# A change to a kernel

A Trainium2 kernel in raw Bass. Each change is traced through the code before it is run; then its result is given, and at the end why.

## The inputs

The reference program's inputs, by name, type and shape:

~~~text
L0_attn_x: float32 [16, 256, 128]
L0_attn_Wq: float32 [128, 1024]
L0_attn_Wkv: float32 [128, 2048]
L0_attn_Wo: float32 [1024, 128]
L0_attn_bo: float32 [128]
L0_ffn_router_W: float32 [128, 15]
L0_ffn_router_b: float32 [15]
L0_ffn_sW1: float32 [128, 128]
L0_ffn_sb1: float32 [128]
L0_ffn_sW2: float32 [128, 128]
L0_ffn_sb2: float32 [128]
L0_ffn_eW1: float32 [15, 128, 128]
L0_ffn_eb1: float32 [15, 128]
L0_ffn_eW2: float32 [15, 128, 128]
L0_ffn_eb2: float32 [15, 128]
L0_c: float32 [16, 128]
L0_wmod: float32 [128, 768]
L1_attn_w_qs: float32 [128, 1024]
L1_attn_w_ks: float32 [128, 1024]
L1_attn_w_vs: float32 [128, 1024]
L1_attn_w_rel_pos_k: float32 [192, 1024]
L1_attn_rel_embed_bias: float32 [1, 8, 1, 128]
L1_attn_rel_pos_bias: float32 [1, 8, 1, 128]
L1_attn_w_out: float32 [1024, 128]
L1_attn_b_out: float32 [128]
L1_ffn_w12: float32 [8, 512, 128]
L1_ffn_w3: float32 [8, 128, 256]
L1_ffn_gate_w: float32 [8, 128]
L1_c: float32 [16, 128]
L1_wmod: float32 [128, 768]
L2_attn_Wqkv: float32 [128, 384]
L2_attn_Wproj: float32 [128, 128]
L2_ffn_gate_w1: float32 [128, 128]
L2_ffn_gate_b1: float32 [128]
L2_ffn_gate_w2: float32 [8, 128]
L2_ffn_gate_b2: float32 [8]
L2_ffn_W1: float32 [512, 128]
L2_ffn_b1: float32 [512]
L2_ffn_W2: float32 [128, 512]
L2_ffn_b2: float32 [128]
L2_ffn_TW1: float32 [8, 512, 128]
L2_ffn_Tb1: float32 [8, 512]
L2_ffn_TW2: float32 [8, 128, 512]
L2_ffn_Tb2: float32 [8, 128]
L2_c: float32 [16, 128]
L2_wmod: float32 [128, 768]
L3_attn_W_q: float32 [128, 128]
L3_attn_W_k: float32 [128, 128]
L3_attn_W_v: float32 [128, 128]
L3_attn_W_o: float32 [128, 128]
L3_ffn_router_w: float32 [128, 8]
L3_ffn_w_gate: float32 [8, 128, 64]
L3_ffn_w_up: float32 [8, 128, 64]
L3_ffn_w_down: float32 [8, 64, 128]
L3_ffn_ws_gate: float32 [128, 128]
L3_ffn_ws_up: float32 [128, 128]
L3_ffn_ws_down: float32 [128, 128]
L3_c: float32 [16, 128]
L3_wmod: float32 [128, 768]
~~~

## The kernel

This version passes the check below. Parts that the changes do not touch are left out, as marked.

~~~python
import math
from contextlib import ExitStack
import numpy as np
import concourse.bass as bass
from concourse import mybir
F32 = mybir.dt.float32
BF16 = mybir.dt.bfloat16
F32R = mybir.dt.float32r
ALU = mybir.AluOpType
ACT = mybir.ActivationFunctionType
AX_X = mybir.AxisListType.X
NB = 16
T = 256
P = 128
NT = T // P
# ... lines 16 to 21 left out
        self.item = base + s // per
        self.count = base * per + s
        self.p = s % per
    def shift(self, by):
        return Step(self.base, self.s + by, self.per)
# ... lines 27 to 29 left out
    def ring(self, n):
        return self.s % n
# ... lines 32 to 39 left out
def wait(eng, sem, step, each=1, extra=0, item=False):
    if not step.real:
        return
    n = (step.item if item else step.count) * each + each - extra
    eng.wait_ge(sem, n)
# ... lines 45 to 56 left out
class Norms:
    def __init__(self, nc, ctx):
        def sb(name, shape):
            return ctx.enter_context(nc.sbuf_tensor(name, shape, F32))
        self.x = sb("x", [P, NB, NT, P])
        self.stats = sb("row_stats", [P, NB, NT, 6])
# ... lines 63 to 68 left out
        self.xn = sb("xn", [P, NT, P])
        self.delta = sb("delta", [P, NT, P])
        self.hT = sb("hT", [P, 2, T])
        self.hT2 = ctx.enter_context(nc.sbuf_tensor("hT2", [P, 2, 2, T], F32R))
def matmul3(pe, out, left, right, start=True, stop=True):
    pe.matmul(out, left[0], right[0], start=start, stop=False, skip_group_check=True)
    pe.matmul(out, left[0], right[1], start=False, stop=False, skip_group_check=True)
    return pe.matmul(out, left[1], right[0], start=False, stop=stop, skip_group_check=True)
def cut_hT(act, n, at, ready, rounded):
    wait(act, ready, at, item=True)
    r = at.s // at.per % 2
    act.copy(n.hT2[:, r, 0, :], n.hT[:, r, :]).then_inc(rounded, 1)
def cut_hT_rest(pool, n, at, rounded, rest_ready):
    wait(pool, rounded, at, item=True)
    r = at.s // at.per % 2
    pool.tensor_tensor(n.hT2[:, r, 1, :], n.hT[:, r, :], n.hT2[:, r, 0, :], ALU.subtract).then_inc(rest_ready, 1)
def var_of_rows(dve, n, chain, var_ready):
    s = n.stats
    dve.tensor_tensor(n.mean[:], s[:, :, :, 1], s[:, :, :, 4], ALU.add)
    dve.tensor_tensor(n.half_gap[:], s[:, :, :, 1], s[:, :, :, 4], ALU.subtract)
    dve.tensor_tensor(n.m2[:], s[:, :, :, 2], s[:, :, :, 5], ALU.add).then_inc(chain, 1)
    dve.wait_ge(chain, 1)
    dve.tensor_scalar(n.mean[:], n.mean[:], 0.5, None, ALU.mult)
    dve.tensor_scalar(n.m2[:], n.m2[:], 1.0 / P, LN_EPS, ALU.mult, ALU.add)
    dve.scalar_tensor_tensor(out=n.half_gap[:], in0=n.half_gap[:], scalar=0.25, in1=n.half_gap[:],
                             op0=ALU.mult, op1=ALU.mult).then_inc(chain, 1)
    dve.wait_ge(chain, 2)
    dve.tensor_tensor(n.var[:], n.m2[:], n.half_gap[:], ALU.add).then_inc(var_ready, 1)
# ... lines 97 to 103 left out
def normalise(dve, n, at, xn_used, xn_ready):
    wait(dve, xn_used, at.shift(-at.per), item=True)
    for t in range(NT):
        k = dve.tensor_scalar(n.xn[:, t, :], n.x[:, at.item, t, :], n.mean[:, at.item, t:t + 1],
                              n.rstd[:, at.item, t:t + 1], ALU.subtract, ALU.mult)
    k.then_inc(xn_ready, 1)
def add_residual(dve, n, at, y, gate, bias, chain, per_item, parts, chain0=2):
    k = at.item * per_item + chain0
    biased = 0 if bias is None else 1
    if "bias" in parts and biased:
        dve.tensor_tensor(n.delta[:], y, bias, ALU.add).then_inc(chain, 1)
    if "gate" in parts:
        if biased:
            dve.wait_ge(chain, k + 1)
        g = gate[:, at.item, :].unsqueeze(1).to_broadcast([P, NT, P])
        dve.tensor_tensor(n.delta[:], n.delta[:] if biased else y, g, ALU.mult).then_inc(chain, 1)
    if "add" in parts:
        dve.wait_ge(chain, k + biased + 1)
        dve.tensor_tensor(n.x[:, at.item, :, :], n.x[:, at.item, :, :], n.delta[:], ALU.add).then_inc(chain, 1)
    if "stats" in parts:
        dve.wait_ge(chain, k + biased + 2)
        for t in range(NT):
            i = dve.bn_stats(n.stats[:, at.item, t, :], n.x[:, at.item, t, :])
        return i
ALL_PARTS = ("bias", "gate", "add", "stats")
def prologue(nc, d, k, first):
    with ExitStack() as ctx:
# ... lines 131 to 141 left out
        with nc.Block() as block:
            @block.sync
            def _(sp):
# ... lines 145 to 149 left out
                sp.dma_start(k.ident[:], d["ident"]).then_inc(sems["consts_in"], 16)
# ... lines 151 to 180 left out
            def _(dve):
# ... lines 182 to 184 left out
                dve.tensor_scalar(k.mod[:, :, 1, :], m[:, :, 1, :], 1.0, None, ALU.add)
# ... lines 186 to 191 left out
                dve.scalar_tensor_tensor(out=gates[:], in0=sign[:], scalar=-1.0, in1=mag[:],
                                         op0=ALU.add, op1=ALU.mult).then_inc(sems["gates"], 1)
                dve.wait_ge(sems["consts_in"], 32)
                dve.tensor_copy(k.ident_bf[:], k.ident[:])
                dve.tensor_copy(k.causal_bf[:], maskf[:])
                for b in range(NB):
                    if b % 4 == 0:
                        dve.wait_ge(sems["x_in"], 4 * b + 16)
                    for t in range(NT):
                        dve.bn_stats(n.stats[:, b, t, :], n.x[:, b, t, :])
def load_gate(sp, k, phase):
    sp.dma_start(k.gate[phase % 2][:], k.gates_dram[:, phase, :].partition_broadcast(P)).then_inc(k.gate_in[phase], 16)
def load_weights(sp, nc, k, d, phase):
    at = 0
# ... lines 206 to 211 left out
    at, views = 0, {}
# ... lines 213 to 227 left out
WEIGHTS = [
    [("wqT0", (16, P), 64), ("wkT0", (16, P), 64), ("wv0", (1024,), P), ("wo0", (8, P), P), ("bo0", (P,), P)],
# ... lines 230 to 236 left out
     ("gb2", (8,), P)],
    ROPE_WEIGHTS[1],
    [("gu", (5, 2, P), P), ("down", (4, 2 * P), P), ("shared", (P,), P), ("rw3", (8,), P)],
]
def causal_transposes(pe, pT, p, ident):
    for block in range(3):
        mm = pe.transpose(pT[:, block * P:(block + 1) * P], p[:, block * P:(block + 1) * P], ident)
    return mm
def modulated(act, k, phase, at, ps, hT, sem):
    act.activation(hT, ps, ACT.Identity, scale=k.mod[:, phase, 1, bass.ds(at.item, 1)],
                   bias=k.mod[:, phase, 0, bass.ds(at.item, 1)]).then_inc(sem, 1)
def attention0(nc, d, k):
    phase, PER = 0, 8
    n = k.norms
    w = weights(k, phase)
    EPS = 1e-8
    C = 3 * P
    with ExitStack() as ctx:
        def sb(name, shape):
            return ctx.enter_context(nc.sbuf_tensor("a0_" + name, shape, F32))
        A = ctx.enter_context(nc.sbuf_tensor("a0_A", [P, 2 * PER, 2, P], F32R))
        xA = ctx.enter_context(nc.sbuf_tensor("a0_xA", [P, 4, 2, T], F32R))
        v = sb("v", [P, 4, NT, P])
        p = sb("p", [P, 2, 2, C])
        pT = sb("pT", [P, 2, 2, C])
        oT = sb("oT", [P, 2, T])
        nmax = sb("nmax", [P, 2, 2, NT])
        sums = sb("sums", [P, 2, 2, NT])
        den = sb("den", [P, 2, 2, NT])
        rec = sb("rec", [P, 2, 2, NT])
        xA_ps = k.banks[0:2]
        s_ps, pT_ps = k.banks[2:4], k.banks[4:6]
        o_ps, y_ps = k.banks[6], k.banks[7]
        names = ("chain", "var", "std", "rstd", "xn", "ht_mm", "ht", "ht_rounded", "ht_cut", "A_mm", "A_rounded", "A_cut",
# ... lines 271 to 277 stand in the diff
            @block.sync
            def _(sp):
                prefetch(sp, nc, k, d, phase)
            @block.gpsimd
            def _(pool):
                def step(at):
                    ni = at.shift(4)
                    if at.p == 4 and ni.real:
                        cut_hT_rest(pool, n, ni, s["ht_rounded"], s["ht_cut"])
                walk(pool, PER, 2, LEAD, LAG, step)
            @block.scalar
            def _(act):
                std_of_rows(act, n, s["var"], s["std"])
                for h in range(2 * PER):
                    act.wait_ge(s["A_mm"], h + 1)
# ... lines 293 to 303 stand in the diff
                            wait(act, s["xA_mm"], nx, 2, 1 - h)
# ... lines 305 to 331 stand in the diff
                pe.wait_ge(k.weights_in[phase], 16 * len(WEIGHTS[phase]))
                for h in range(2 * PER):
                    if h >= 4:
                        pe.wait_ge(s["A_cut"], h - 3)
                    pe.matmul(k.banks[h % 4][:, 0:P], w["wqT0"][:, h, :], w["wkT0"][:, h, :], start=True, stop=True
# ... lines 337 to 343 stand in the diff
                            wait(pe, s["ht_cut"], nx, item=True)
                        for h in range(2):
                            wait(pe, s["xA"], nx.shift(-1), 2, 1 - h)
                            for t in range(NT if h else 0):
                                pe.matmul(xA_ps[1][:, T + t * P:T + (t + 1) * P], n.hT[:, item, t * P:(t + 1) * P],
# ... lines 349 to 363 stand in the diff
                        wait(pe, s["xA"], nx, 2, 1)
# ... lines 365 to 406 stand in the diff
                var_of_rows(dve, n, s["chain"], s["var"])
                rstd_of_rows(dve, n, s["std"], s["rstd"])
                dve.wait_ge(k.weights_in[phase], 16 * len(WEIGHTS[phase]))
                for h in range(2 * PER):
                    dve.wait_ge(s["A_rounded"], h + 1)
                    dve.scalar_tensor_tensor(out=A[:, h, 1, :], in0=k.banks[h % 4][:, 0:P], scalar=64 ** -0.5,
                                             in1=A[:, h, 0, :], op0=ALU.mult, op1=ALU.subtract).then_inc(s["A_cut"], 1)
                dve.wait_ge(k.gate_in[phase], 16)
                def residual(item, *parts):
                    return add_residual(dve, n, item, y_ps[:, 0:T].rearrange("p (t d) -> p t d", t=NT),
# ... lines 417 to 427 stand in the diff
                        r = b1.ring(2)
                        wait(dve, s["exp"], b1, 2)
                        dve.tensor_scalar(den[:, r], sums[:, r], EPS, None, ALU.add).then_inc(s["den"], 1)
                        wait(dve, s["den"], b1)
                        dve.reciprocal(rec[:, r], den[:, r]).then_inc(s["rec"], 1)
                        wait(dve, s["rec"], b1)
                        for h in range(2):
                            for t in range(NT):
# ... lines 436 to 441 stand in the diff
                                wait(dve, s["xA_rounded"], nx, 2, 1)
                            else:
# ... lines 444 to 467 stand in the diff
        load_weights(sp, nc, k, d, phase + 1)
        load_gate(sp, k, phase + 1)
def build(nc, d, out, phases, first=0):
    with ExitStack() as ctx:
        k = Shared()
        k.norms = Norms(nc, ctx)
        k.banks = [ctx.enter_context(nc.psum_tensor(f"bank{i}", [P, 512], F32)) for i in range(8)]
        k.ident = ctx.enter_context(nc.sbuf_tensor("ident", [P, P], F32))
        k.ident_bf = ctx.enter_context(nc.sbuf_tensor("ident_bf", [P, P], BF16))
        k.causal_bf = ctx.enter_context(nc.sbuf_tensor("causal_bf", [P, P], BF16))
        k.spare = ctx.enter_context(nc.sbuf_tensor("spare", [1, 1], F32))[:]
        k.mod = ctx.enter_context(nc.sbuf_tensor("mod", [P, 8, 2, NB], F32))
        k.gate = [ctx.enter_context(nc.sbuf_tensor(f"gate{i}", [P, NB, P], F32)) for i in range(2)]
        k.arena = [ctx.enter_context(nc.sbuf_tensor(f"arena{i}", [P, ARENA[i]], F32)) for i in range(2)]
        k.gates_dram = nc.dram_tensor("gates_dram", (NB, 8, P), F32, kind="Internal").ap()
        k.weights_in = [ctx.enter_context(nc.semaphore(f"weights_in{i}")) for i in range(len(WEIGHTS))]
        k.gate_in = [ctx.enter_context(nc.semaphore(f"gate_in{i}")) for i in range(len(WEIGHTS))]
        stored = ctx.enter_context(nc.semaphore("stored"))
        prologue(nc, d, k, first)
        for f in phases:
            f(nc, d, k)
        with nc.Block() as block:
            @block.sync
            def _(sp):
                for g in range(4):
                    sp.dma_start(out.rearrange("b (t p) d -> p b t d", p=P)[:, 4 * g:4 * g + 4],
                                 k.norms.x[:, 4 * g:4 * g + 4]).then_inc(stored, 16)
                sp.wait_ge(stored, 64)
def start_norms(dve, n, s):
    var_of_rows(dve, n, s["chain"], s["var"])
    rstd_of_rows(dve, n, s["std"], s["rstd"])
def softmax_top(dve, s, spare, at, E, K, r, b, acc_each=1, transposed=True):
    k = at.item * 5
# ... lines 501 to 504 left out
    link(dve.reciprocal(b["rec"][:], b["sums"][:]), 1)
# ... lines 506 to 517 left out
    before = at.shift(-at.per)
    wait(dve, s["acc"], before.shift(-before.p - 1), acc_each)
# ... lines 520 to 522 left out
def router_tiles(nc, ctx, pre, E):
# ... lines 524 to 528 left out
    sb("nmax", NT)
    sb("sums", NT)
# ... lines 531 to 537 left out
def ffn0(nc, d, k):
    phase, PER, E, K = 1, 16, 15, 3
    n = k.norms
    w = weights(k, phase)
    with ExitStack() as ctx:
        def sb(name, shape):
            return ctx.enter_context(nc.sbuf_tensor("f0_" + name, shape, F32))
# ... lines 545 to 548 left out
        h_ps, y_ps = k.banks[0:2], k.banks[2:4]
        ht_ps, rt_ps, cwT_ps = k.banks[4], k.banks[5], k.banks[6]
        names = ("chain", "var", "std", "rstd", "xn", "ht_mm", "ht", "rt_mm", "logits", "nmax", "rexp", "top", "cw",
                 "cwT_mm", "cwT", "h_mm", "hidden", "y_mm", "acc", "res", "pads")
        s = signals(nc, ctx, "f0_", names)
        LAST = PER - 1
        with nc.Block() as block:
# ... lines 556 to 559 left out
            def _(act):
                std_of_rows(act, n, s["var"], s["std"])
                act.wait_ge(k.weights_in[phase], 16 * len(WEIGHTS[phase]))
                def step(at):
                    nx, ni = at.shift(1), at.shift(PER)
                    if nx.real:
                        wait(act, s["h_mm"], nx)
                        wait(act, s["y_mm"], nx.shift(-2))
                        act.activation(hidden[:, nx.ring(2), :], h_ps[nx.ring(2)][:, 0:T], ACT.Relu,
                                       bias=w["e1b"][:, nx.p:nx.p + 1]).then_inc(s["hidden"], 1)
                    r = (at.s // PER + 1) % 2
                    if at.p == 6 and ni.real:
                        wait(act, s["ht_mm"], ni, item=True)
                        wait(act, s["h_mm"], at.shift(-7))
                        modulated(act, k, phase, ni, ht_ps[:, 0:T], n.hT[:, r, :], s["ht"])
                    if at.p == 9 and ni.real:
                        wait(act, s["nmax"], ni, item=True)
                        for t in range(NT):
                            i = act.activation(b["e"][:, t, :], b["logits"][:, t, :], ACT.Exp, bias=b["nmax"][:, t:t + 1],
                                               accum_out=b["sums"][:, t:t + 1])
                        i.then_inc(s["rexp"], 1)
                    if at.p == 13 and ni.real:
                        wait(act, s["cwT_mm"], ni, item=True)
                        wait(act, s["y_mm"], at.shift(-14))
                        act.copy(cwT[:, r, :], cwT_ps[0:16, 0:T]).then_inc(s["cwT"], 1)
                walk(act, PER, 2, 12, 1, step)
            @block.tensor
            def _(pe):
                pe.wait_ge(k.weights_in[phase], 16 * len(WEIGHTS[phase]))
                def step(at):
                    nx, ni = at.shift(1), at.shift(PER)
                    if nx.real:
                        if nx.p == 0:
                            wait(pe, s["ht"], nx, item=True)
                        wait(pe, s["hidden"], nx.shift(-2))
                        pe.matmul(h_ps[nx.ring(2)][:, 0:T], w["e1w"][:, nx.p, :], n.hT[:, nx.s // PER % 2, :],
                                  start=True, stop=True).then_inc(s["h_mm"], 1)
                    r = (at.s // PER + 1) % 2
                    if at.p == 6 and ni.real:
                        wait(pe, s["xn"], ni, item=True)
                        wait(pe, s["ht"], ni.shift(-PER), item=True)
                        for t in range(NT):
                            mm = pe.transpose(ht_ps[:, t * P:(t + 1) * P], n.xn[:, t, :], k.ident[:])
                        mm.then_inc(s["ht_mm"], 1)
                    if at.p == 8 and ni.real:
                        wait(pe, s["ht"], ni, item=True)
                        wait(pe, s["logits"], ni.shift(-PER), item=True)
                        for t in range(NT):
                            mm = pe.matmul(rt_ps[:, t * E:(t + 1) * E], n.hT[:, r, t * P:(t + 1) * P], w["rw"][:],
                                           start=True, stop=True)
                        mm.then_inc(s["rt_mm"], 1)
                    if at.p == 13 and ni.real:
                        wait(pe, s["cw"], ni, item=True)
                        wait(pe, s["cwT"], ni.shift(-PER), item=True)
                        for t in range(NT):
                            mm = pe.transpose(cwT_ps[0:16, t * P:(t + 1) * P], b["cw"][:, r, t, :], k.ident[:])
                        mm.then_inc(s["cwT_mm"], 1)
                    if at.real:
                        wait(pe, s["hidden"], at)
                        wait(pe, s["acc"], at.shift(-2))
                        last = at.p == LAST
                        if last:
                            wait(pe, s["cwT"], at, item=True)
                        for t in range(NT):
                            y = y_ps[at.ring(2)][:, t * P:(t + 1) * P]
                            mm = pe.matmul(y, hidden[:, at.ring(2), t * P:(t + 1) * P], w["e2w"][:, at.p, :],
                                           start=(t == 0), stop=not last, skip_group_check=True)
                            if last:
                                mm = pe.matmul(y, cwT[:, at.s // PER % 2, t * P:(t + 1) * P], w["e2b"][:],
                                               start=False, stop=True, skip_group_check=True)
                        mm.then_inc(s["y_mm"], 1)
                walk(pe, PER, 2, 12, 1, step)
            @block.vector
            def _(dve):
# ... lines 634 to 640 left out
                def step(at):
                    ni = at.shift(PER)
                    r = (at.s // PER + 1) % 2
                    if at.p == 4 and ni.real:
                        normalise(dve, n, ni, s["ht_mm"], s["xn"])
                    if at.p == 9 and ni.real:
                        wait(dve, s["rt_mm"], ni, item=True)
                        dve.tensor_tensor(b["logits"][:], rt_ps[:, 0:NT * E].rearrange("p (t e) -> p t e", t=NT),
                                          w["rb"][:].unsqueeze(1).to_broadcast([P, NT, E]), ALU.add).then_inc(s["logits"], 1)
                        wait(dve, s["logits"], ni, item=True)
                        dve.tensor_reduce(b["nmax"][:], b["logits"][:], AX_X, ALU.max, negate=True).then_inc(s["nmax"], 1)
                    if at.p == 11 and ni.real:
                        softmax_top(dve, s, k.spare, ni, E, K, r, b)
                    if at.real:
                        wait(dve, s["y_mm"], at)
                        wait(dve, s["acc"], at.shift(-1))
                        y, c = y_ps[at.ring(2)], b["cw"][:, at.s // PER % 2]
                        if at.p == 0:
                            wait(dve, s["cw"], at, item=True)
                            wait(dve, s["res"], at.shift(-PER), item=True)
                        if at.p == LAST:
                            dve.tensor_tensor(acc[:], acc[:], y[:, 0:T].rearrange("p (t d) -> p t d", t=NT),
                                              ALU.add).then_inc(s["acc"], 1)
                            wait(dve, s["acc"], at)
                            add_residual(dve, n, at, acc[:], k.gate[phase % 2], None, s["chain"], 2, ALL_PARTS
                                         ).then_inc(s["res"], 1)
# ... lines 667 to 676 left out
def attention1(nc, d, k):
    phase, PER = 2, 8
# ... lines 679 to 683 left out
    with ExitStack() as ctx:
        def sb(name, shape):
            return ctx.enter_context(nc.sbuf_tensor("a1_" + name, shape, F32))
        def cut_sb(name, shape):
            return ctx.enter_context(nc.sbuf_tensor("a1_" + name, shape, F32R))
        A = cut_sb("A", [P, PER, 2, P])
# ... lines 690 to 695 left out
        xA = cut_sb("xA", [P, 2, 2, T])
# ... lines 697 to 700 left out
        pT = sb("pT", [P, 2, NT, T])
        oT = sb("oT", [P, 2, T])
        top = sb("top", [P, 2, NT])
        nmax = sb("nmax", [P, 2, NT])
        sums = sb("sums", [P, 2, NT])
# ... lines 706 to 709 left out
        s_ps, pT_ps, o_ps, y_ps = k.banks[4:8]
# ... lines 711 to 716 left out
        LAST = PER - 1
        LEAD, LAG = 7, 3
        def halves(x, i, first, end):
            return [x[:, i, part, first:end] for part in range(2)]
        with nc.Block() as block:
# ... lines 722 to 749 left out
            def _(act):
                std_of_rows(act, n, s["var"], s["std"])
                def round_R(h):
                    act.wait_ge(s["R_mm"], h + 1)
                    act.copy(R[:, h, 0, :], k.banks[4 + h % 2][:]).then_inc(s["R_rounded"], 1)
# ... lines 755 to 766 left out
                def step(at):
                    n2, b1, b2 = at.shift(2), at.shift(-1), at.shift(-2)
                    if b2.real:
                        wait(act, s["o_mm"], b2)
                        wait(act, s["y_mm"], b2.shift(-2))
                        act.copy(oT[:, b2.ring(2), :], o_ps[:, 0:T]).then_inc(s["oT"], 1)
                    if n2.real:
                        wait(act, s["xA_mm"], n2)
                        wait(act, s["s_mm"], n2.shift(-2))
                        act.activation(xA[:, n2.ring(2), 0, :], qh_ps[:, 0:T], ACT.Identity,
                                       bias=c_col[:, n2.p:n2.p + 1]).then_inc(s["xA_rounded"], 1)
                        wait(act, s["v_mm"], n2)
                        wait(act, s["o_mm"], n2.shift(-4))
                        act.copy(v[:, n2.ring(4)], v_ps[:, 0:T].rearrange("p (t d) -> p t d", t=NT)
                                 ).then_inc(s["v"], 1)
                    if at.p == 3:
                        ni = at.shift(5)
                        if ni.real:
                            wait(act, s["ht_mm"], ni, item=True)
                            modulated(act, k, phase, ni, qh_ps[:, T:2 * T], n.hT[:, ni.s // PER % 2, :], s["ht"])
                            cut_hT(act, n, ni, s["ht"], s["ht_rounded"])
                    if b1.real:
                        wait(act, s["pT_mm"], b1)
                        wait(act, s["o_mm"], b1.shift(-2))
                        act.copy(pT[:, b1.ring(2)], pT_ps[:].rearrange("p (j q) -> p j q", j=NT)
                                 ).then_inc(s["pT"], 1)
                    if at.real:
                        r = at.ring(2)
                        wait(act, s["nmax"], at)
                        wait(act, s["pT_mm"], at.shift(-2))
                        for t in range(NT):
                            i = act.activation(p[:, r, t, :], p[:, r, t, :], ACT.Exp, bias=nmax[:, r, t:t + 1],
                                               accum_out=sums[:, r, t:t + 1])
                        i.then_inc(s["exp"], 1)
                walk(act, PER, 2, LEAD, LAG, step)
            @block.tensor
            def _(pe):
# ... lines 804 to 819 left out
                for h in range(PER):
# ... lines 821 to 830 left out
                    if h == 1:
                        pe.wait_ge(s["bias"], 1)
# ... lines 833 to 842 left out
                def step(at):
# ... lines 844 to 878 left out
                    if b2.real:
                        wait(pe, s["oT"], b2)
                        before = b2.shift(-PER)
                        if b2.p == 0 and before.real:
                            pe.wait_ge(s["chain"], before.item * 3 + 3)
                        for t in range(NT):
                            mm = pe.matmul(y_ps[:, t * P:(t + 1) * P], oT[:, b2.ring(2), t * P:(t + 1) * P],
                                           w["wo1"][:, b2.p, :], start=(b2.p == 0 and t == 0), stop=(b2.p == LAST),
                                           skip_group_check=True)
# ... lines 888 to 905 left out
            def _(dve):
# ... lines 907 to 927 left out
                def residual(item, *parts):
                    return add_residual(dve, n, item, y_ps[:, 0:T].rearrange("p (t d) -> p t d", t=NT),
                                        k.gate[phase % 2], w["bo1"].unsqueeze(1).to_broadcast([P, NT, P]), s["chain"],
                                        3, parts)
                def step(at):
                    n2, b1, b2 = at.shift(2), at.shift(-1), at.shift(-2)
                    ended = b2.real and b2.p == LAST
                    after = at.shift(-3).real and at.p == 2
# ... lines 936 to 966 left out
                        dve.tensor_scalar(nmax[:, r], top[:, r], -1.0, None, ALU.mult).then_inc(s["nmax"], 1)
# ... lines 968 to 981 left out
def ffn1(nc, d, k):
    phase, PER, E = 3, 8, 8
# ... lines 984 to 986 left out
    with ExitStack() as ctx:
        def sb(name, shape):
            return ctx.enter_context(nc.sbuf_tensor("f1_" + name, shape, F32))
# ... lines 990 to 1003 left out
        h1_ps, h2_ps, y_ps = k.banks[0:2], k.banks[2:4], k.banks[4:6]
# ... lines 1005 to 1008 left out
        LAST, LEAD, LAG = PER - 1, 8, 1
        with nc.Block() as block:
# ... lines 1011 to 1042 left out
            def _(pe):
                pe.wait_ge(k.weights_in[phase], 16 * len(WEIGHTS[phase]))
                def step(at):
                    nx, ni = at.shift(1), at.shift(PER)
                    if nx.real:
# ... lines 1048 to 1051 left out
                        hT = [n.hT2[:, nx.s // PER % 2, part, :] for part in range(2)]
# ... lines 1053 to 1163 left out
def rope_attention(nc, d, k, phase):
    PER, H, DH, PARTS = 8, 16, 8, 3
# ... lines 1166 to 1170 left out
    C = 3 * P
    with ExitStack() as ctx:
        def sb(name, shape):
            return ctx.enter_context(nc.sbuf_tensor(f"a{phase}_{name}", shape, F32))
# ... lines 1175 to 1181 left out
        pT = sb("pT", [P, 2, 2, C])
        o = sb("o", [P, T])
        oT = sb("oT", [P, T])
        nmax = sb("nmax", [P, 2, 2, NT])
        sums = sb("sums", [P, 2, NT, H])
# ... lines 1187 to 1190 left out
        misc_ps, o_ps = k.banks[0:2]
        s_ps, pT_ps = (k.banks[2:4], k.banks[4:6]), k.banks[6:8]
# ... lines 1193 to 1197 left out
        LEAD, LAG = 2 * PER - 3, 5
# ... lines 1199 to 1203 left out
        with nc.Block() as block:
# ... lines 1205 to 1252 left out
                        pool.tensor_tensor(oT[:], o[:], scale[:], ALU.mult).then_inc(s["oT"], 1)
                walk(pool, PER, 2, LEAD, LAG, step)
            @block.scalar
            def _(act):
                std_of_rows(act, n, s["var"], s["std"])
                act.wait_ge(s["v0"], 1)
                def step(at):
                    b1, ni, ni2, pi = at.shift(-1), at.shift(PER), at.shift(2 * PER), at.shift(-PER)
                    def exps(h):
                        r, head = at.ring(2), at.p + 8 * h
                        wait(act, s["nmax"], at, 2, 1 - h)
                        for t in range(NT):
                            c = slice(0, P) if t == 0 else slice(P, C)
                            i = act.activation(p[:, r, h, c], s_ps[at.ring(2)][h][:, c], ACT.Exp,
                                               bias=nmax[:, r, h, t:t + 1],
                                               accum_out=sums[:, place(at), t, head:head + 1])
                        i.then_inc(s["exp"], 1)
# ... lines 1270 to 1300 left out
            def _(pe):
# ... lines 1302 to 1307 left out
                def step(at):
# ... lines 1309 to 1313 left out
                    for h in range(2):
# ... lines 1315 to 1318 left out
                        if n1.real:
# ... lines 1320 to 1322 left out
                            pe.matmul(bank[:, 0:P], q[:, 0:P], keys[:, 0:P], start=True, stop=False,
                                      skip_group_check=True)
                            pe.matmul(bank[:, P:C], q[:, P:T], keys, start=False, stop=False,
                                      skip_group_check=True)
# ... lines 1327 to 1330 left out
                    if b2.real:
# ... lines 1332 to 1336 left out
                        for j in range(NT):
                            for h in range(2):
                                head = b2.p + 8 * h
                                g = head // 4 * 32
                                mm = pe.matmul(o_ps[g:g + 32, j * P:T], v[:, place(b2), j, head, :],
                                               pT[:, b2.ring(2), h, 0:T] if j == 0 else pT[:, b2.ring(2), h, T:C],
                                               start=(j == 0 and head % 4 == 0), stop=(j == 1 and head % 4 == 3),
                                               skip_group_check=True)
# ... lines 1345 to 1386 left out
            def _(dve):
# ... lines 1388 to 1396 left out
                def step(at):
                    b1, ni, pi, ni2 = at.shift(-1), at.shift(PER), at.shift(-PER), at.shift(2 * PER)
                    if at.real:
                        for h in range(2):
                            wait(dve, s["s_mm"], at, 2, 1 - h)
                            wait(dve, s["exp"], at.shift(-2), 2)
                            for t in range(NT):
                                i = dve.tensor_reduce(nmax[:, at.ring(2), h, t:t + 1],
                                                      s_ps[at.ring(2)][h][:, 0:P] if t == 0 else s_ps[at.ring(2)][h][:, P:C], AX_X, ALU.max,
                                                      negate=True)
# ... lines 1407 to 1428 left out
                        dve.tensor_copy(pT[:, b1.ring(2), 0, :], pT_ps[0][:, 0:C]).then_inc(s["pT0"], 1)
# ... lines 1430 to 1435 left out
def ffn2(nc, d, k):
    phase, PER, E = 5, 4, 8
    n = k.norms
    w = weights(k, phase)
    with ExitStack() as ctx:
        def sb(name, shape):
            return ctx.enter_context(nc.sbuf_tensor("f2_" + name, shape, F32))
        merged = sb("merged", [P, 2, CAT])
        hT = sb("hT", [P, 4, T])
# ... lines 1445 to 1449 left out
        ht_ps, gh_ps, g_ps, u_ps, y_ps = k.banks[0], k.banks[1], k.banks[2], k.banks[3:5], k.banks[5]
# ... lines 1451 to 1453 left out
        LEAD, LAG = 8, 1
        with nc.Block() as block:
# ... lines 1456 to 1459 left out
            def _(act):
                std_of_rows(act, n, s["var"], s["std"])
                act.wait_ge(k.weights_in[phase], 16 * len(WEIGHTS[phase]))
                def step(at):
                    i2 = at.shift(2 * PER)
                    if at.real:
# ... lines 1466 to 1468 left out
                        act.activation(uT[:, at.ring(2), :], u_ps[at.ring(2)][:, 0:T], ACT.Gelu_apprx_tanh,
                                       bias=merged[:, at.s // PER % 2, c:c + 1]).then_inc(s["u"], 1)
# ... lines 1471 to 1474 left out
                    if at.p == 2 and i2.real:
                        wait(act, s["gh_mm"], i2, item=True)
                        act.activation(gate_hidden[:], gh_ps[:, 0:T], ACT.Relu, bias=w["gb1"][:, 0:1],
                                       accum_out=hidden_sum[:]).then_inc(s["sum"], 1)
# ... lines 1479 to 1550 left out
def ffn3(nc, d, k):
    phase, PER, E, K = 7, 5, 8, 6
    n = k.norms
    w = weights(k, phase)
    with ExitStack() as ctx:
        def sb(name, shape):
            return ctx.enter_context(nc.sbuf_tensor("f3_" + name, shape, F32))
# ... lines 1558 to 1562 left out
        gu_ps, y_ps = k.banks[0:2], k.banks[2:4]
# ... lines 1564 to 1567 left out
        LAST, LEAD, LAG = PER - 1, 5, 2
# ... lines 1569 to 1653 left out
                        dve.tensor_reduce(b["nmax"][:], rt_ps[:, 0:NT * E].rearrange("p (t e) -> p t e", t=NT), AX_X,
                                          ALU.max, negate=True).then_inc(s["nmax"], 1)
# ... lines 1656 to 1777 left out
~~~

## The check

Each version is built for the chip and then run in the instruction-level simulator with its race detector on. The run must end, and the outputs must be finite and agree with the reference within bounds. A version can fail by a data race, a semaphore race, a deadlock, NaN or inf, wrong values, a read of memory that it has not written, or a refusal by the build. The simulator fills memory that was never written with NaN and refuses most reads of bytes that still belong to an earlier tile.

## Change 1, to the kernel above

~~~diff
--- before.py
+++ after.py
@@ -271,7 +271,7 @@
                  "xA_mm", "xA_rounded", "xA", "v", "s_mm",
                  "nmax", "masked", "exp", "den", "rec", "p", "pT_mm", "pT0", "pT1", "o_mm", "oT", "y_mm", "res")
         s = signals(nc, ctx, "a0_", names)
-        LAST, LEAD, LAG = PER - 1, 6, 3
+        LAST, LEAD, LAG = PER - 1, 6, 4
         def halves(x, i, first, end):
             return [x[:, i, part, first:end] for part in range(2)]
         with nc.Block() as block:
@@ -293,11 +293,22 @@
                     act.activation(A[:, h, 0, :], k.banks[h % 4][:, 0:P], ACT.Identity, scale=64 ** -0.5
                                    ).then_inc(s["A_rounded"], 1)
                 def step(at):
-                    nx, b1, b2 = at.shift(1), at.shift(-1), at.shift(-2)
-                    if b2.real:
-                        wait(act, s["o_mm"], b2)
-                        wait(act, s["y_mm"], b2.shift(-2))
-                        act.copy(oT[:, b2.ring(2), :], o_ps[:, 0:T]).then_inc(s["oT"], 1)
+                    nx, b1, b2, b3 = at.shift(1), at.shift(-1), at.shift(-2), at.shift(-3)
+                    def exps(h):
+                        r = at.ring(2)
+                        wait(act, s["nmax"], at, 2, 1 - h)
+                        wait(act, s["masked"], at, 2, 1 - h)
+                        wait(act, s["pT_mm"], at.shift(-2), 2)
+                        act.activation(p[:, r, h, 0:P], s_ps[h][:, 0:P], ACT.Exp,
+                                       bias=nmax[:, r, h, 0:1], accum_out=sums[:, r, h, 0:1])
+                        act.activation(p[:, r, h, P:C], s_ps[h][:, T:2 * T], ACT.Exp,
+                                       bias=nmax[:, r, h, 1:2], accum_out=sums[:, r, h, 1:2]).then_inc(s["exp"], 1)
+                    if b1.real:
+                        wait(act, s["pT_mm"], b1, 2)
+                        wait(act, s["o_mm"], b1.shift(-2))
+                        act.copy(pT[:, b1.ring(2), 1, :], pT_ps[1][:, 0:C]).then_inc(s["pT1"], 1)
+                    if at.real:
+                        exps(0)
                     if nx.real:
                         wait(act, s["s_mm"], nx.shift(-2), 2)
                         for h in range(2):
@@ -305,27 +316,18 @@
                             act.copy(xA[:, 2 * nx.ring(2) + h, 0, :], xA_ps[h][:, 0:T]).then_inc(s["xA_rounded"], 1)
                         wait(act, s["o_mm"], nx.shift(-4))
                         act.copy(v[:, nx.ring(4)], xA_ps[1][:, T:2 * T].rearrange("p (t d) -> p t d", t=NT)).then_inc(s["v"], 1)
+                    if at.real:
+                        exps(1)
+                    if b3.real:
+                        wait(act, s["o_mm"], b3)
+                        wait(act, s["y_mm"], b3.shift(-2))
+                        act.copy(oT[:, b3.ring(2), :], o_ps[:, 0:T]).then_inc(s["oT"], 1)
                     if at.p == 4:
                         ni = at.shift(4)
                         if ni.real:
                             wait(act, s["ht_mm"], ni, item=True)
                             modulated(act, k, phase, ni, xA_ps[0][:, T:2 * T], n.hT[:, ni.s // PER % 2, :], s["ht"])
                             cut_hT(act, n, ni, s["ht"], s["ht_rounded"])
-                    if b1.real:
-                        wait(act, s["pT_mm"], b1, 2)
-                        wait(act, s["o_mm"], b1.shift(-2))
-                        act.copy(pT[:, b1.ring(2), 1, :], pT_ps[1][:, 0:C]).then_inc(s["pT1"], 1)
-                    if at.real:
-                        r = at.ring(2)
-                        for h in range(2):
-                            wait(act, s["nmax"], at, 2, 1 - h)
-                            wait(act, s["masked"], at, 2, 1 - h)
-                            wait(act, s["pT_mm"], at.shift(-2), 2)
-                            act.activation(p[:, r, h, 0:P], s_ps[h][:, 0:P], ACT.Exp,
-                                           bias=nmax[:, r, h, 0:1], accum_out=sums[:, r, h, 0:1])
-                            act.activation(p[:, r, h, P:C], s_ps[h][:, T:2 * T], ACT.Exp,
-                                           bias=nmax[:, r, h, 1:2], accum_out=sums[:, r, h, 1:2]
-                                           ).then_inc(s["exp"], 1)
                 walk(act, PER, 2, LEAD, LAG, step)
             @block.tensor
             def _(pe):
@@ -337,7 +339,29 @@
                               ).then_inc(s["A_mm"], 1)
                 pe.wait_ge(s["A_cut"], 2 * PER)
                 def step(at):
-                    nx, b1, b2 = at.shift(1), at.shift(-1), at.shift(-2)
+                    nx, b1, b2, b3 = at.shift(1), at.shift(-1), at.shift(-2), at.shift(-3)
+                    if at.real:
+                        for h in range(2):
+                            wait(pe, s["xA"], at, 2, 1 - h)
+                            wait(pe, s["exp"], at.shift(-1), 2, 1 - h)
+                            for t in range(NT):
+                                mm = matmul3(pe, s_ps[h][:, t * T:(t + 1) * T],
+                                             halves(xA, 2 * at.ring(2) + h, t * P, (t + 1) * P),
+                                             halves(n.hT2, at.s // PER % 2, 0, T), start=(t == 0))
+                            mm.then_inc(s["s_mm"], 1)
+                    if b1.real:
+                        wait(pe, s["p"], b1)
+                        wait(pe, s["pT0"], b1.shift(-1))
+                        wait(pe, s["pT1"], b1.shift(-1))
+                        for h in range(2):
+                            causal_transposes(pe, pT_ps[h], p[:, b1.ring(2), h, :], k.ident[:]).then_inc(s["pT_mm"], 1)
+                    if at.real:
+                        for h in range(2):
+                            wait(pe, s["nmax"], at, 2, 1 - h)
+                            pe.matmul(s_ps[h][:, 0:P], k.ident_bf[:], k.causal_bf[:], start=False, stop=True,
+                                      skip_group_check=True)
+                            pe.matmul(s_ps[h][:, T + P:2 * T], k.ident_bf[:], k.causal_bf[:], start=False, stop=True,
+                                      skip_group_check=True).then_inc(s["masked"], 1)
                     if nx.real:
                         c, item = nx.p * P, nx.s // PER % 2
                         if nx.p == 0:
@@ -349,15 +373,6 @@
                                           w["wv0"][:, c:c + P], start=True, stop=True)
                             matmul3(pe, xA_ps[h][:, 0:T], halves(A, 2 * nx.p + h, 0, P), halves(n.hT2, item, 0, T)
                                     ).then_inc(s["xA_mm"], 1)
-                    if at.real:
-                        for h in range(2):
-                            wait(pe, s["xA"], at, 2, 1 - h)
-                            wait(pe, s["exp"], at.shift(-1), 2, 1 - h)
-                            for t in range(NT):
-                                mm = matmul3(pe, s_ps[h][:, t * T:(t + 1) * T],
-                                             halves(xA, 2 * at.ring(2) + h, t * P, (t + 1) * P),
-                                             halves(n.hT2, at.s // PER % 2, 0, T), start=(t == 0))
-                            mm.then_inc(s["s_mm"], 1)
                     ni = at.shift(4)
                     if at.p == 4 and ni.real:
                         wait(pe, s["xn"], ni, item=True)
@@ -365,42 +380,29 @@
                         for t in range(NT):
                             mm = pe.transpose(xA_ps[0][:, T + t * P:T + (t + 1) * P], n.xn[:, t, :], k.ident[:])
                         mm.then_inc(s["ht_mm"], 1)
-                    if b1.real:
-                        wait(pe, s["p"], b1)
-                        wait(pe, s["pT0"], b1.shift(-1))
-                        wait(pe, s["pT1"], b1.shift(-1))
-                        for h in range(2):
-                            causal_transposes(pe, pT_ps[h], p[:, b1.ring(2), h, :], k.ident[:]).then_inc(s["pT_mm"], 1)
                     if b2.real:
-                        wait(pe, s["oT"], b2)
-                        before = b2.shift(-PER)
-                        if b2.p == 0 and before.real:
-                            pe.wait_ge(s["chain"], before.item * 3 + 3)
-                        for t in range(NT):
-                            mm = pe.matmul(y_ps[:, t * P:(t + 1) * P], oT[:, b2.ring(2), t * P:(t + 1) * P],
-                                           w["wo0"][:, b2.p, :], start=(b2.p == 0 and t == 0),
-                                           stop=(b2.p == LAST), skip_group_check=True)
-                        mm.then_inc(s["y_mm"], 1)
-                    if at.real:
-                        for h in range(2):
-                            wait(pe, s["nmax"], at, 2, 1 - h)
-                            pe.matmul(s_ps[h][:, 0:P], k.ident_bf[:], k.causal_bf[:], start=False, stop=True,
-                                      skip_group_check=True)
-                            pe.matmul(s_ps[h][:, T + P:2 * T], k.ident_bf[:], k.causal_bf[:], start=False, stop=True,
-                                      skip_group_check=True).then_inc(s["masked"], 1)
-                    if b1.real:
-                        wait(pe, s["pT0"], b1)
-                        wait(pe, s["pT1"], b1)
-                        wait(pe, s["v"], b1)
-                        wait(pe, s["oT"], b1.shift(-1))
-                        r = b1.ring(2)
+                        wait(pe, s["pT0"], b2)
+                        wait(pe, s["pT1"], b2)
+                        wait(pe, s["v"], b2)
+                        wait(pe, s["oT"], b2.shift(-1))
+                        r = b2.ring(2)
                         for j in range(NT):
                             for h in range(2):
                                 mm = pe.matmul(o_ps[64 * h:64 * h + 64, j * P:T],
-                                               v[:, b1.ring(4), j, 64 * h:64 * h + 64],
+                                               v[:, b2.ring(4), j, 64 * h:64 * h + 64],
                                                pT[:, r, h, 0:T] if j == 0 else pT[:, r, h, T:C],
                                                start=(j == 0), stop=(j == 1), skip_group_check=True)
                         mm.then_inc(s["o_mm"], 1)
+                    if b3.real:
+                        wait(pe, s["oT"], b3)
+                        before = b3.shift(-PER)
+                        if b3.p == 0 and before.real:
+                            pe.wait_ge(s["chain"], before.item * 3 + 3)
+                        for t in range(NT):
+                            mm = pe.matmul(y_ps[:, t * P:(t + 1) * P], oT[:, b3.ring(2), t * P:(t + 1) * P],
+                                           w["wo0"][:, b3.p, :], start=(b3.p == 0 and t == 0),
+                                           stop=(b3.p == LAST), skip_group_check=True)
+                        mm.then_inc(s["y_mm"], 1)
                 walk(pe, PER, 2, LEAD, LAG, step)
             @block.vector
             def _(dve):
@@ -417,11 +419,11 @@
                                         k.gate[phase % 2], w["bo0"].unsqueeze(1).to_broadcast([P, NT, P]), s["chain"],
                                         3, parts)
                 def step(at):
-                    nx, b1, b2 = at.shift(1), at.shift(-1), at.shift(-2)
-                    ended = b2.real and b2.p == LAST
-                    after = at.shift(-3).real and at.p == 2
+                    nx, b1, b2, b3 = at.shift(1), at.shift(-1), at.shift(-2), at.shift(-3)
+                    ended = b3.real and b3.p == LAST
+                    after = at.shift(-4).real and at.p == 3
                     if after:
-                        residual(at.shift(-3), "add")
+                        residual(at.shift(-4), "add")
                     if at.p == 2 and at.shift(6).real:
                         normalise(dve, n, at.shift(6), s["ht_mm"], s["xn"])
                     if b1.real:
@@ -436,6 +438,22 @@
                                 c = p[:, r, h, 0:P] if t == 0 else p[:, r, h, P:C]
                                 i = dve.tensor_scalar(c, c, rec[:, r, h, t:t + 1], None, ALU.mult)
                         i.then_inc(s["p"], 1)
+                    if at.real:
+                        for h in range(2):
+                            wait(dve, s["s_mm"], at, 2, 1 - h)
+                            wait(dve, s["exp"], at.shift(-2), 2)
+                            dve.tensor_reduce(nmax[:, at.ring(2), h, :],
+                                              s_ps[h][:].rearrange("p (t k) -> p t k", t=NT), AX_X, ALU.max,
+                                              negate=True).then_inc(s["nmax"], 1)
+                    if after:
+                        residual(at.shift(-4), "stats").then_inc(s["res"], 1)
+                    if b1.real:
+                        wait(dve, s["pT_mm"], b1, 2, 1)
+                        wait(dve, s["o_mm"], b1.shift(-2))
+                        dve.tensor_copy(pT[:, b1.ring(2), 0, :], pT_ps[0][:, 0:C]).then_inc(s["pT0"], 1)
+                    if ended:
+                        wait(dve, s["y_mm"], b3)
+                        residual(b3, "bias")
                     if nx.real:
                         for h in range(2):
                             if h == 0:
@@ -444,24 +462,8 @@
                                 wait(dve, s["v"], nx)
                             dve.tensor_tensor(xA[:, 2 * nx.ring(2) + h, 1, :], xA_ps[h][:, 0:T],
                                               xA[:, 2 * nx.ring(2) + h, 0, :], ALU.subtract).then_inc(s["xA"], 1)
-                    if after:
-                        residual(at.shift(-3), "stats").then_inc(s["res"], 1)
-                    if at.real:
-                        for h in range(2):
-                            wait(dve, s["s_mm"], at, 2, 1 - h)
-                            wait(dve, s["exp"], at.shift(-2), 2)
-                            dve.tensor_reduce(nmax[:, at.ring(2), h, :],
-                                              s_ps[h][:].rearrange("p (t k) -> p t k", t=NT), AX_X, ALU.max,
-                                              negate=True).then_inc(s["nmax"], 1)
                     if ended:
-                        wait(dve, s["y_mm"], b2)
-                        residual(b2, "bias")
-                    if b1.real:
-                        wait(dve, s["pT_mm"], b1, 2, 1)
-                        wait(dve, s["o_mm"], b1.shift(-2))
-                        dve.tensor_copy(pT[:, b1.ring(2), 0, :], pT_ps[0][:, 0:C]).then_inc(s["pT0"], 1)
-                    if ended:
-                        residual(b2, "gate")
+                        residual(b3, "gate")
                 walk(dve, PER, 2, LEAD, LAG, step)
 def prefetch(sp, nc, k, d, phase):
     if phase + 1 < len(WEIGHTS):
~~~

### Trace

1. Hunks in order.
- Constants: `LAG` goes from 3 to 4.
- ACT: `b3` added; pT1(i-1) moves first; `exps(0)` and `exps(1)` surround the xA/v copies; the oT copy moves to b3 and stands before `if at.p == 4`. Touches `p`, `sums`, `pT`, `xA`, `v`, `oT`, banks 0, 1, 2, 3, 5, 6.
- PE: order becomes s_mm(i), pT_mm(i-1), masked(i), xA_mm(i+1), ht transposes, o_mm(i-2), y_mm(i-3). Touches banks 0 to 7.
- DVE: `ended` uses b3, `after` uses shift(-4) and p 3; nmax(i), pT0(i-1) and bias now precede the xA(i+1) remainder. Touches `x`, `delta`, `stats`, `nmax`, `pT`, `xA`, banks 0 to 4 and 7.

2. Tail. The last step is s = 127. `ended` for it needs s = 130, with p = 2. `after` needs s = 131, with p = 3, and 131 - 4 = 127. Four trailing steps are needed and `LAG` is 4. The body of `walk` is left out, so only the arithmetic is checked. First trips: s = -6 normalises item 0, s = -4 transposes it, s = -1 makes xA(0). These agree with `LEAD` 6.

3. Can the engines block each other? PE step i needs xA(i) and exp(i-1), both from step i-1. pT_mm(i-1) needs p(i-1), which DVE makes from exp(i-1) early in its step i. masked(i) needs nmax(i), which needs s_mm(i), earlier on PE. xA_mm(i+1) needs xA(i). o_mm(i-2) needs oT(i-3), which ACT makes late in step i after masked(i) and xA_mm(i+1), both earlier on PE. Its other ACT needs are o_mm(i-3) and y_mm(i-5), from PE steps i-1 and i-2.
At p = 2 DVE waits y_mm(i-3) before making xA(i+1). PE reaches y_mm(i-3) without xA(i+1), because `wait(pe, s["xA"], nx, 2, 1)` stands only under p = 4. At p = 4 DVE has no y_mm wait, so xA(i+1) h0 arrives. No cycle appears.

4. Two-slot buffers.
- `pT`: slot of pT(i-1) was last read by o_mm(i-3); both writers have `wait(…, s["o_mm"], b1.shift(-2))`.
- `oT`: slot of i-3 was read by y_mm(i-5); `wait(act, s["y_mm"], b3.shift(-2))` covers it.
- `p` and `sums`: `wait(act, s["pT_mm"], at.shift(-2), 2)` follows the DVE reads through p(i-2).
- `v`, four slots: v(i+1) replaces v(i-3), and `wait(act, s["o_mm"], nx.shift(-4))` names i-3.
- `xA`: part 0 waits s_mm(i-1); part 1 follows through xA_rounded or v.
- `nmax`: DVE waits exp(i-2).

5. Residual chain. Item 0 has base count 2: bias gives 3, gate 4, add 5. PE's `before.item * 3 + 3` is 3 for item 0, so y_mm of item 1's p 0 (at.p = 3) follows the bias read made at p = 2. `delta` is consumed at p = 3, long before the next bias. This holds.

6. Banks 2 to 7. s_mm(i) on bank 2 + h waits exp(i-1) of that h, and masked waits nmax. The t = 0 `start` clears the bank's bits and the mask then accumulates; the interposed pT_mm writes are to banks 4 and 5, so the s_ps bits survive. pT_mm(i-1) waits pT0(i-2) and pT1(i-2). o_mm(i-2) waits oT(i-3) on bank 6. Bank 7 is step 5.

7. Bank 1. xA_mm(i+1) h1 and the v matmuls wait xA(i) h1; DVE issued that after `wait(dve, s["v"], nx)` of the previous trip, so ACT's reads are over.

8. Bank 0 holds two things: xA_ps[0][:, 0:T] and, at p = 4, the transposed next item in [:, T:2T]. The transposes wait xn and xA(i+1) h0, so the xA readers have finished. ACT then reads it in `modulated(act, k, phase, ni, xA_ps[0][:, T:2 * T], …)`. Question: what holds PE's next write of bank 0 behind this ACT read?

Take i = 4. ACT's step 4 runs: pT1(3), exps(0) of 4, xA(5) copies, v(5), exps(1) of 4, oT(1), then modulated and cut_hT. PE after ht_mm runs:
- o_mm(2): waits pT0(2), pT1(2), v(2), oT(1). All precede modulated on ACT.
- y_mm(1): waits oT(1), again before modulated.
- step 5, s_mm(5): waits xA(5) and exp(4), which is exps(1), before modulated.
- pT_mm(4): waits p(4), made from exp(4); pT0(3); pT1(3), ACT's first act in step 4.
- masked(5): waits nmax(5), which DVE makes from s_mm(5) and exp(3).
- xA_mm(6) h0: nx.p is 6, so the ht_cut wait does not apply; `wait(pe, s["xA"], nx.shift(-1), 2, 1 - h)` wants xA(5) h0, which preceded even ht_mm.

The matmul3 then writes bank 0, columns 0:T. No wait on that path names ht, ht_rounded, or any ACT increment after modulated. pT1(4) is the first such ACT increment, and PE asks for it only at step 6.

9. Was the order carried elsewhere before? The removed o_mm(i-1) block in step i waited `wait(pe, s["pT1"], b1)`, and the old ACT made pT1(i-1) after modulated. That wait therefore closed PE's step before xA_mm(i+2). Moving pT1 to the head of the ACT step, and o_mm to b2, removes that order from both ends. DVE gives no substitute: `normalise` waits ht_mm, not ht, and its p(4) and nmax(5) depend only on exps.

10. Do disjoint columns excuse it? The Trainium skill's PSUM page says a TensorE write and a ScalarE read of one bank and quadrant collide even at disjoint columns, and asks for ordering by bank. Both accesses span all 128 partitions, so all four quadrants are shared. The intervening work makes actual overlap in time unlikely, but timing is not an order, and an unordered pair is what a race detector looks for. It recurs for every item with a successor.

11. Other bank 0 pairs: the ht transposes for the next item come eight steps later, after pT1 waits, and are ordered. `hT` and `hT2` slots are guarded by ht_cut at nx.p = 0 and by the ht_mm order on PE.

12. Weighing: no cycle, no stale slot and no value fault was found. The one fault is PE's xA_mm(6) write to bank 0 against ACT's modulated read at p = 4, unordered. The forecast is a race report on that bank; the remaining doubt is whether the detector judges this pair by order rather than by simulated overlap.

Verdict before the run: it fails with a data race (chance of passing: 11 in 100).

### Result

The version failed with a data race.

~~~text
PsumBankConflict: PSUM bank conflict (core 0): PE WRITE(bank0) and the earlier Activation READ(bank0) both use PSUM bank 0, partitions 0-31, and nothing orders them: the earlier instruction is Activation instruction #67 and engine PE is only synchronized with Activation instructions through #66.
Prior Instruction I-355 : ACT Activation wait:S[a0_ht_mm]>=2 out=[dt.float32@hT_set+256:[[512, 128], [1, 256]]] in=[dt.float32@bank0_set+256:[[512, 128], [1, 256]], dt.float32@mod_set+1:[[256, 128], [1, 1]], dt.float32@mod_set+17:[[256, 128], [1, 1]], 0] func=ActivationFunctionType.Identity  update:S[a0_ht]++1
Current Instruction I-1856 :  PE Matmult wait:S[a0_xA]>=11 out=[dt.float32@bank0_set:[[512, 128], [1, 256]]] in=[dt.float32r@hT2_set:[[1024, 128], [1, 256]], dt.float32r@a0_A_set+3072:[[4096, 128], [1, 128]]] start_tensor_calc=True stop_tensor_calc=False tile_size=(128, 128) tile_position=(0, 0) 
~~~

## Trying a fix

Step 8 found this fault. Activation I-355, `wait:S[a0_ht_mm]>=2`, is item 1's `modulated` read. PE I-1856 is xA_mm(6) h0: `S[a0_xA]>=11` is 5 * 2 + 2 - 1, and `a0_A_set+3072` is head 12. PE needs `ht` before that write.

~~~diff
--- before.py
+++ after.py
@@ -367,4 +367,6 @@
                         if nx.p == 0:
                             wait(pe, s["ht_cut"], nx, item=True)
+                        if nx.p == 6:
+                            wait(pe, s["ht"], nx.shift(2), item=True)
                         for h in range(2):
                             wait(pe, s["xA"], nx.shift(-1), 2, 1 - h)
~~~

At nx.p 6, `nx.shift(2)` is p 0 of the next item, so PE waits for the `ht` increment of the transposes one step earlier; item 1 gives 2. After the last item the step is likely not real, so nothing is awaited. ACT reaches `modulated` needing only PE work up to at.p 4, so no cycle appears. The next `ht` increment needs a later `ht_mm`. A second fault hidden behind this one is the remaining risk, and it weighs little. Chance of passing: 88 in 100.

The patched version passed the check.

The pass confirms that `ht`, incremented by `modulated` itself, supplies the missing order, with no cycle; it was not run on a chip. The patch cures the fault at the last point on PE before bank 0's next write, and keeps the change whole. It gives up letting xA_mm(6) and what follows on PE run ahead of `modulated`. By the printed order on ACT the same wait could also stand earlier on PE, after the transposes; that was not run. That the step after the last item is not real rests on left-out lines.

## Why change 1 failed

The deciding rule is the Trainium skill's on its PSUM page: accesses of two engines are ordered by bank and quadrant, and disjoint columns do not excuse a pair. Before the change PE's o_mm(3), in step 4, waited for pT1(3), which ACT then made after `modulated`; that wait, meant for `pT`, protected bank 0 too.

On a chip an overlap would raise `PSUM_COLLISION`, and colliding reads mostly return wrong data. Whether the two would overlap was not run; without the wait nothing forbids it.

The trace in hindsight. The forecast before the run was right, by the true cause. Step 8 decided it by naming the very pair in the message, and step 9 found the lost protection.

Step 8's "All precede modulated on ACT" is wrong for pT0(2), which DVE makes and not ACT; that wait carries no order after `modulated` either, so the finding stands. Step 9's "its p(4) and nmax(5) depend only on exps" is false too: nmax(5) also waits for s_mm(5), as step 8 had said. The conclusion stands, since s_mm(5) carries no order after `modulated`.

Step 2 rested on the left-out `walk`. The failing run settles step 12's doubt: the detector judges this pair by order. The trace named no second fault, and the patched version showed none.

To carry over. When a software pipeline's stages are moved, list for each PSUM bank which wait orders each engine's access before another engine's next access to the same bank and quadrant, including waits meant for other buffers such as pT1 here, and check that each pair is still ordered.
